# A change to a kernel

A Trainium2 kernel in raw Bass. Each change is traced through the code before it is run; then its result is given, and at the end why.

## The inputs

From the reference program:

~~~python
kernel_name = 'mk_adaln_d1_jaxref_r8_401119'
_drawn_inputs = setup_inputs
def setup_inputs(seed: int=0):
    np.random.seed(seed)
    _w = jnp.asarray
    def _L0_attn_setup():
        import jax, jax.numpy as jnp
        import numpy as np
        B, SQ, H = (2, 256, 256)
        NH = 16
        HN = H // NH
        key = jax.random.key(seed)
        ks = jax.random.split(key, 6)
        query = jax.random.normal(ks[0], (B, SQ, H), dtype=jnp.float32)
        k_in = jax.random.normal(ks[1], (B, SQ, H), dtype=jnp.float32)
        v_in = jax.random.normal(ks[2], (B, SQ, H), dtype=jnp.float32)
        Wqkv = jax.random.normal(ks[3], (3 * H, H), dtype=jnp.float32) * (1.0 / np.sqrt(H))
        Wproj = jax.random.normal(ks[4], (H, H), dtype=jnp.float32) * (1.0 / np.sqrt(H))
        bproj = jnp.zeros((H,), dtype=jnp.float32)
        return {'query': query, 'key': k_in, 'value': v_in, 'Wqkv': Wqkv, 'Wproj': Wproj, 'bproj': bproj}
    _L0_attn_in = _L0_attn_setup()
    def _L0_ffn_setup():
        import jax, jax.numpy as jnp
        import numpy as np
        TOP_K = 2
        key = jax.random.key(seed)
        ks = jax.random.split(key, 4)
        G, S, F, E, H = (4, 256, 256, 8, 256)
        return {'x': jax.random.normal(ks[0], (G, S, F), dtype=jnp.float32), 'router_logits': jax.random.normal(ks[1], (F, E), dtype=jnp.float32) * 0.02, 'gating_einsum': jax.random.normal(ks[2], (E, 2, H, F), dtype=jnp.float32) * 0.02, 'linear': jax.random.normal(ks[3], (E, H, F), dtype=jnp.float32) * 0.02, 'per_expert_scale': jnp.ones((E,), dtype=jnp.float32), 'router_scale': jnp.ones((F,), dtype=jnp.float32)}
    _L0_ffn_in = _L0_ffn_setup()
    _L0_c = _w((lambda *s: np.random.randn(*s).astype(np.float32) * 0.05)(4, 256))
    _L0_wmod = _w((lambda *s: np.random.randn(*s).astype(np.float32) * 0.05)(256, 6 * 256) * 256 ** (-0.5))
    _d = {'L0_attn_query': _L0_attn_in['query'], 'L0_attn_key': _L0_attn_in['key'], 'L0_attn_value': _L0_attn_in['value'], 'L0_attn_Wqkv': _L0_attn_in['Wqkv'], 'L0_attn_Wproj': _L0_attn_in['Wproj'], 'L0_attn_bproj': _L0_attn_in['bproj'], 'L0_ffn_router_logits': _L0_ffn_in['router_logits'], 'L0_ffn_gating_einsum': _L0_ffn_in['gating_einsum'], 'L0_ffn_linear': _L0_ffn_in['linear'], 'L0_ffn_per_expert_scale': _L0_ffn_in['per_expert_scale'], 'L0_ffn_router_scale': _L0_ffn_in['router_scale'], 'L0_c': _L0_c, 'L0_wmod': _L0_wmod}
    _x0 = _d['L0_attn_query']
    _d['L0_attn_query'] = jax.random.normal(jax.random.fold_in(jax.random.key(seed), 1), (4, 512, 256), dtype=_x0.dtype)
    del _x0
    return _d
def setup_inputs(seed=0):
    import zlib
    import numpy as np
    out = dict(_drawn_inputs(seed))
    spreads = {'L0_attn_bproj': (0.0, 0.326),
     'L0_ffn_per_expert_scale': (1.0, 0.6),
     'L0_ffn_router_scale': (1.0, 0.6)}
    factors = {'L0_ffn_router_logits': 8.0, 'L0_ffn_gating_einsum': 8.0, 'L0_ffn_linear': 8.0}
    for name, (base, spread) in spreads.items():
        noise = np.random.default_rng([zlib.crc32(name.encode()), seed]).standard_normal(out[name].shape)
        drawn = base * np.exp(spread * noise) if base else spread * noise
        out[name] = jnp.asarray(drawn.astype(out[name].dtype))
    for name, factor in factors.items():
        out[name] = (out[name] * factor).astype(out[name].dtype)
    return out
~~~

## The kernel

This version passes the check below. Parts that the changes do not touch are left out, as marked.

~~~python
from contextlib import ExitStack
import concourse.bass as bass
from concourse import mybir
F32 = mybir.dt.float32
BF16 = mybir.dt.bfloat16
U32 = mybir.dt.uint32
I32 = mybir.dt.int32
ACT = mybir.ActivationFunctionType
ALU = mybir.AluOpType
AX = mybir.AxisListType.X
P = 128
B, SQ, H = 4, 512, 256
NH, HN = 16, 16
TB = SQ // P
NT = B * TB
KC = H // P
NQ = B * NH // 4
PR = 6 * HN
MR = 3
E = 8
CAP = (B * SQ * 2 + E * (P - 1)) // P
SEG = B * SQ + P
FULL = B * SQ * 2 // P
DUMMY = E * SEG
ROWS = DUMMY + (CAP - FULL) * P
BIG = 32768.0
EPS_LN, EPS_RMS = 1e-5, 1e-6
SA, CA, GA, SB, CB, GB = range(6)
def adaln_block(nc, query, w_qkv, w_proj, b_proj, router_w, gating, linear,
                expert_scale, router_scale, cond, w_mod, out):
    ctx = ExitStack()
    with ctx:
        def sb(name, shape, dt=F32):
            return ctx.enter_context(nc.sbuf_tensor(name, shape, dt))
        def sem(name):
            return ctx.enter_context(nc.semaphore(name))
        def dram(name, shape, dt=F32):
            return nc.dram_tensor(name, shape, dt, kind="Internal").ap()
        qk_d = dram("qk_d", [2, NQ, 3, 64, SQ], BF16)
        ctx_d = dram("ctx_d", [NQ, P, SQ])
        mod_d = dram("mod_d", [B, 6 * H])
        slots_d = dram("slots_d", [ROWS, H])
        made_d = dram("made_d", [CAP * P, H])
        ident = sb("ident", [P, P])
        minus_half = sb("minus_half", [P, 16])
        identb = sb("identb", [P, P], BF16)
        x_sb = sb("x_sb", [P, NT, H])
        w_T = sb("w_T", [P, KC, 3 * H])
# ... lines 49 to 73 left out
        rest = sb("rest", [P, 2, SQ])
        v_all = sb("v_all", [P, NQ, TB, P])
        v_st = area[:, 0:4 * H].rearrange("p (n x) -> p n x", n=2)
        qst = sb("qst", [P, 4, 4 * SQ], BF16)
# ... lines 78 to 100 left out
        def small(*shape, dt=F32):
# ... lines 102 to 106 left out
            assert taken[0] <= 8 * H
            v = v if dt == F32 else v.bitcast(dt)
            if len(shape) == 2:
                v = v.rearrange("p (a b) -> p a b", a=shape[0])
# ... lines 111 to 126 left out
        earlier = sb("earlier", [P, E * E])
# ... lines 128 to 143 left out
        ps = ctx.enter_context(nc.psum_tensor("ps", [P, 8, 512], F32))
# ... lines 145 to 177 left out
        stack_loaded = [sem(f"stack_loaded{n}") for n in range(4)]
        mrow_loaded = [sem(f"mrow_loaded{n}") for n in range(4)]
        s_ready = sem("s_ready")
        s_reduced = sem("s_reduced")
# ... lines 182 to 186 left out
        v_staged = sem("v_staged")
        pv_done = sem("pv_done")
        ctx_evac = sem("ctx_evac")
        ctx_stored = [sem(f"ctx_stored{n}") for n in range(2)]
        ctx_loaded = [sem(f"ctx_loaded{n}") for n in range(B)]
        ctx_ready = sem("ctx_ready")
# ... lines 193 to 214 left out
        xs_loaded = [sem(f"xs_loaded{n}") for n in range(2)]
        xs_turned, xsT_ready, gate_done, gelu_ready, acts_ready, acts_turned, actsT_ready, down_done, made_ready = (
            sem(n) for n in ("xs_turned", "xsT_ready", "gate_done", "gelu_ready", "acts_ready", "acts_turned",
                             "actsT_ready", "down_done", "made_ready"))
        made_stored = [sem(f"made_stored{n}") for n in range(2)]
        back_loaded = [sem(f"back_loaded{n}") for n in range(8)]
        out_ready = sem("out_ready")
# ... lines 222 to 224 left out
        S_BANK, ST_BANK, PV_BANK, M_BANK = 0, 2, 6, 7
        m_ps = ps[:, M_BANK, 0:P // 2].bitcast(BF16)
        STACK = [(0, 3), (3 * HN, 2), (5 * HN, 1)]
        @block.sync
        def _(sp):
# ... lines 230 to 269 left out
            def load_stack(i, par):
                for side, stack in ((0, qst), (1, kst)):
                    rows = qk_d[side, i] if isinstance(i, int) else \
                        qk_d[side, bass.ds(i, 1)].rearrange("o p r x -> (o p) r x")
                    rows = rows.rearrange("p (d h) x -> p d (h x)", d=HN)
                    for piece, (r0, n) in enumerate(STACK):
                        src = rows[0:n] if side == 0 else rows[piece:piece + 1].to_broadcast([n, HN, 4 * SQ])
                        sp.dma_start(stack[r0:r0 + n * HN, par, :], src).then_inc(stack_loaded[par], 16)
            def load_mrow(par4, par2):
                sp.dma_start(qst[PR:PR + MR, par4, :], m_T[:, par2, :]).then_inc(mrow_loaded[par4], 16)
            for m in range(4):
                sp.wait_ge(qk_stored[m], 32)
            for i in range(4):
                load_stack(i, i)
            sp.wait_ge(v_done, 2 * B)
            for n, row in enumerate((GA, SB, CB, GB)):
                sp.dma_start(mod_b[:, n, :, :],
                             mod_d[:, row * H:(row + 1) * H].partition_broadcast(P)).then_inc(modb_loaded, 16)
            sp.wait_ge(wT_done, 4)
            sp.dma_start(lin[:, :, :, :], linear.rearrange("e (k p) f -> p e k f", p=P)).then_inc(lin_loaded, 16)
            sp.wait_ge(const_ready, 1)
            for n in range(CAP - FULL):
                sp.dma_start(slots_d[DUMMY + n * P:DUMMY + (n + 1) * P, :], zeros[:, :]).then_inc(pad_stored, 16)
            sp.wait_ge(m_evac, 1)
            load_mrow(0, 0)
            for m in range(4):
                sp.wait_ge(qk_stored[m], 32 * B)
            def quad(it, u, more):
                i = 4 * it + u
                if more or u < 3:
                    sp.wait_ge(m_evac, i + 2)
                    load_mrow((u + 1) % 4, (u + 1) % 2)
                if more:
                    sp.wait_ge(st_ready, 8 * i + 8)
                    load_stack(i + 4, u)
                sp.wait_ge(ctx_evac, i + 1)
                dst = ctx_d[i] if isinstance(i, int) else ctx_d[bass.ds(i, 1)]
                sp.dma_start(dst, ctx_o[:, u % 2, :]).then_inc(ctx_stored[u % 2], 16)
            with sp.Fori(0, 3) as it:
                for u in range(4):
                    quad(it, u, True)
            for u in range(4):
                quad(3, u, False)
            for n in range(2):
                sp.wait_ge(ctx_stored[n], 16 * NQ // 2)
            for b in range(B):
                for kc in range(KC):
                    src = ctx_d[8 * kc:8 * kc + 8, 32 * b:32 * b + HN, :]
                    sp.dma_start(ctx_n[:, kc, b, :], src).then_inc(ctx_loaded[b], 16)
                    src = ctx_d[8 * kc:8 * kc + 8, 32 * b + HN:32 * b + HN + 1, :].to_broadcast([8, HN, SQ])
                    sp.dma_start(sums[:, kc, b, :], src).then_inc(ctx_loaded[b], 16)
            sp.wait_ge(tab_ready, 1)
            for e in range(E):
                row = sp.value_load(run_i[0:1, e:e + 1], min_val=e * SEG, max_val=e * SEG + B * SQ)
                sp.dma_start(slots_d[bass.ds(row, P), :], zeros[:, :]).then_inc(pad_stored, 16)
            sp.wait_ge(pad_stored, 16 * (E + CAP - FULL))
            sp.wait_ge(sent, 16 * 2 * NT)
            def load_slots(t, u):
                row = sp.value_load(tab_i[0:1, bass.ds(t, 1)], min_val=0, max_val=ROWS - P)
                sp.dma_start(xs[:, u, :], slots_d[bass.ds(row, P), :]).then_inc(xs_loaded[u], 16)
            def store_made(t, u):
                sp.wait_ge(made_ready, t + 1)
                sp.dma_start(made_d[bass.ds(t * P, P), :], made[:, u, :]).then_inc(made_stored[u], 16)
            load_slots(0, 0)
            load_slots(1, 1)
            def tile(t, u, more):
                if more:
                    sp.wait_ge(xs_turned, t + 1)
                    load_slots(t + 2, u)
                store_made(t, u)
            with sp.Fori(0, (CAP - 3) // 2) as it:
                for u in range(2):
                    tile(2 * it + u, u, True)
            for t in range(CAP - 3, CAP):
                tile(t, t % 2, t + 2 < CAP)
            out_v = out.rearrange("b (t p) h -> (b t) p h", p=P)
            for n in range(NT):
# ... lines 347 to 350 left out
        def _(pool):
# ... lines 352 to 358 left out
            def inverse_deviation(b):
                pool.wait_ge(var_ready, b + 1)
                pool.tensor_scalar(rstd[:, :], mv[:, :, 1], EPS_LN, None, ALU.add).then_inc(var_eps, 1)
                pool.wait_ge(var_eps, b + 1)
                pool.tensor_tensor(rstd[:, :], rstd[:, :], minus_half[:, 0:TB], ALU.pow).then_inc(rstd_ready, 1)
# ... lines 364 to 402 left out
                    .then_inc(mid_ready, 1)
            def stage_v(i, par2):
                pool.wait_ge(v_init, 2)
                pool.tensor_copy(v_st[:, par2, :], v_all[:, bass.ds(i, 1), :, :].rearrange("p o t c -> p (o t c)"))\
                    .then_inc(v_staged, 1)
            def split_max(j, par2):
                pc = mpc[:, par2, 0:48].rearrange("p (s n) -> p s n", s=MR)
                pool.tensor_tensor(pc[:, 0, :], negm[:, par2, :], ones[:, 0:16], ALU.mult).then_inc(split1, 1)
                pool.wait_ge(split1, j + 1)
                pool.tensor_tensor(mrest[:, par2, :], negm[:, par2, :], pc[:, 0, :], ALU.subtract).then_inc(split2, 1)
                pool.wait_ge(split2, j + 1)
                pool.tensor_tensor(pc[:, 1, :], mrest[:, par2, :], ones[:, 0:16], ALU.mult).then_inc(split3, 1)
                pool.wait_ge(split3, j + 1)
                pool.tensor_tensor(pc[:, 2, :], mrest[:, par2, :], pc[:, 1, :], ALU.subtract).then_inc(m_split, 1)
            pool.wait_ge(v_evac, 2 * B)
            stage_v(0, 0)
            for j in range(2):
                pool.wait_ge(s_reduced, 16 * (j + 1))
                split_max(j, j)
            def quad(it, u, more):
                i = 4 * it + u
                if more or u < 3:
                    pool.wait_ge(pv_done, 4 * i)
                    stage_v(i + 1, (u + 1) % 2)
                if more or u < 2:
                    pool.wait_ge(s_reduced, 16 * (i + 3))
                    pool.wait_ge(m_turned, i + 1)
                    split_max(i + 2, u % 2)
            with pool.Fori(0, 3) as it:
                for u in range(4):
                    quad(it, u, True)
            pool.wait_ge(modb_loaded, 64)
            pool.wait_ge(bp_loaded, 16)
            pool.wait_ge(xn_ready, B)
            for u in range(4):
                quad(3, u, False)
                pool.tensor_tensor(rest[:, 0, 0:H], mod_b[:, 0, u, :], bp_b[:, :], ALU.mult).then_inc(pool_step, 1)
                pool.wait_ge(pool_step, 2 + u)
                for t in range(TB):
                    last = pool.tensor_tensor(x_sb[:, u * TB + t, :], x_sb[:, u * TB + t, :], rest[:, 0, 0:H], ALU.add)
                last.then_inc(xb_ready, 1)
                pool.wait_ge(xb_ready, u + 1)
                for k in range(KC):
                    last = pool.tensor_tensor(wp_g[:, u, k, :], wp_T[:, k, :], mod_b[:, 0, u, :], ALU.mult)
                last.then_inc(wpg_ready, 1)
                pool.wait_ge(wpg_ready, u + 1)
            def power(out_, in_, scale, eps, added, ready, b):
                pool.tensor_scalar(out_, in_, scale, eps, ALU.mult, ALU.add).then_inc(added, 1)
                pool.wait_ge(added, b + 1)
                pool.tensor_tensor(out_, out_, minus_half[:, 0:TB], ALU.pow).then_inc(ready, 1)
            for b in range(B):
                pool.wait_ge(var2_ready, b + 1)
                power(rstd2, mv2[:, :, 1], 1.0, EPS_LN, var2_eps, rstd2_ready, b)
                pool.wait_ge(ssq_ready, b + 1)
                power(rrms[:, b * TB:(b + 1) * TB], ssq[:, b * TB:(b + 1) * TB], 1.0 / H, EPS_RMS, ssq_eps, rrms_ready, b)
                pool.wait_ge(slot_ready, b + 1)
                for n in range(b * TB, (b + 1) * TB):
                    for c in range(2):
                        pool.indirect_dma_start(out=slots_d, out_offset=bass.IndirectOffsetOnAxis(ap=slot_i[:, c, n:n + 1], axis=0),
                                                in_=h2[:, n, :], in_offset=None).then_inc(sent, 16)
            pool.wait_ge(rows_ready, 1)
            for n in range(2):
                pool.wait_ge(made_stored[n], 16 * (CAP // 2 + (CAP % 2 if n == 0 else 0)))
            for n in range(NT):
                if n >= 8:
                    pool.wait_ge(out_ready, n - 7)
                for c in range(2):
                    pool.indirect_dma_start(out=back[:, n % 8, c, :], out_offset=None, in_=made_d,
                                            in_offset=bass.IndirectOffsetOnAxis(ap=slot_b[:, c, n:n + 1], axis=0))\
                        .then_inc(back_loaded[n % 8], 16)
        @block.scalar
        def _(act):
            act.wait_ge(mod_loaded, 48)
            act.activation(sig[:, :, :], cT[:, :, :], ACT.Exp, scale=-1.0).then_inc(sig_exp, 1)
            for s in range(4):
                act.wait_ge(wT_done, s + 1)
                dst = w_T[:, :, s * H:(s + 1) * H] if s < 3 else wp_T[:, :, :]
                act.activation(dst, ps[:, s, :].rearrange("p (k n) -> p k n", k=KC), ACT.Copy).then_inc(wT_evac, 1)
            act.wait_ge(modT_ready, 1)
            act.wait_ge(v_init, 2)
            def evac_hT(b):
                act.wait_ge(xT_done, b + 1)
                if b >= 2:
                    act.wait_ge(v_done, 2 * (b - 1))
                for k in range(KC):
                    last = act.activation(hT[:, b % 2, k, :], ps[:, k, :], ACT.Identity,
                                          bias=modT[:, SA * KC + k, b:b + 1], scale=modT[:, CA * KC + k, b:b + 1])
                last.then_inc(hT_ready, 1)
            evac_hT(0)
            for b in range(B):
                for m in range(4):
                    n = 4 * b + m
                    act.wait_ge(qk_done, n + 1)
                    if b >= 1:
                        act.wait_ge(qk_stored[m], 32 * b)
                    act.activation(pieces[:, m, 0, :], ps[:, 2 + m, :], ACT.Copy,
                                   scale=HN ** -0.5 if m < 2 else 1.0).then_inc(hi_ready, 1)
                if b + 1 < B:
                    evac_hT(b + 1)
# ... lines 502 to 509 left out
                if b % 2:
                    for e in range(2 * (b - 1), 2 * (b + 1)):
                        act.wait_ge(gate_turned, e + 1)
                        act.activation(gate_T[:, e, :, :], ps[:, 2 + 2 * (e % 2):4 + 2 * (e % 2), :], ACT.Copy)\
                            .then_inc(gate_evac, 1)
            def exps(n, pair, slot):
                act.wait_ge(st_ready, n + 1)
                act.activation(probs[:, slot, pair * 2 * SQ:(pair + 1) * 2 * SQ],
                               ps[:, ST_BANK + 2 * pair:ST_BANK + 2 * pair + 2, :], ACT.Exp).then_inc(exp_done, 1)
            def evac_m(j, par2):
                act.wait_ge(m_turned, j + 1)
                act.activation(m_T[:, par2, :], m_ps[0:48, :], ACT.Copy).then_inc(m_evac, 1)
            def evac_ctx(i, par2):
                act.wait_ge(pv_done, 4 * i + 4)
                act.activation(ctx_o[:, par2, :], ps[:, PV_BANK, :], ACT.Copy).then_inc(ctx_evac, 1)
            evac_m(0, 0)
            exps(0, 0, 0)
            exps(1, 1, 0)
            def quad(it, u, more):
                i = 4 * it + u
                for k in range(4):
                    if k < 3 or more or u < 3:
                        act.wait_ge(pv_done, 4 * i + k)
                        for pair in range(2):
                            exps(8 * i + 2 * (k + 1) + pair, pair, (k + 1) % 2)
                    if k == 2 and (more or u < 3):
                        if not isinstance(it, int) and u < 1:
                            act.wait_ge(mrow_loaded[3], 16 * it)
                        else:
                            act.wait_ge(mrow_loaded[(u - 1) % 4], 16 * (it + (1 if u >= 1 else 0)))
                        evac_m(i + 1, (u + 1) % 2)
                act.wait_ge(ctx_stored[u % 2], 16 * (2 * it + u // 2))
                evac_ctx(i, u % 2)
            with act.Fori(0, 3) as it:
                for u in range(4):
                    quad(it, u, True)
            for u in range(4):
                quad(3, u, False)
            def x1_out(b):
                for n in range(b * TB, (b + 1) * TB):
                    act.wait_ge(proj_done, n + 1)
                    act.activation(x_sb[:, n, :], ps[:, n % 2, 0:H], ACT.Copy).then_inc(x1_ready, 1)
            x1_out(0)
            for b in range(B):
                act.wait_ge(nbias2_ready, b + 1)
                for t in range(TB):
                    last = act.activation(h2[:, b * TB + t, :], x_sb[:, b * TB + t, :], ACT.Identity,
                                          bias=nbias2[:, t:t + 1], scale=rstd2[:, t:t + 1])
                last.then_inc(normed2, 1)
                if b + 1 < B:
                    x1_out(b + 1)
                act.wait_ge(h2_ready, b + 1)
                for t in range(TB):
                    n = b * TB + t
                    if n:
                        act.wait_ge(squared, n)
                    act.activation(squares, h2[:, n, :], ACT.Square, accum_out=ssq[:, n:n + 1]).then_inc(squared, 1)
                act.wait_ge(squared, TB * (b + 1))
                act.activation(guard[:, 0:1], ssq[:, b * TB:b * TB + 1], ACT.Copy).then_inc(ssq_ready, 1)
                for t in range(TB):
                    n = b * TB + t
                    act.wait_ge(h2_turned, n + 1)
                    if n >= 4:
                        act.wait_ge(logit_done, n - 3)
                    act.activation(h2T[:, n % 4, :, :], ps[:, 2 + n % 2, 0:H].rearrange("p (k x) -> p k x", k=KC),
                                   ACT.Copy).then_inc(h2T_ready, 1)
                act.wait_ge(d_ready, b + 1)
                act.activation(prob[:, :, :], logit[:, :, :], ACT.Exp).then_inc(e_ready, 1)
            def take_xsT(t, u):
                act.wait_ge(xs_turned, t + 1)
                if not (isinstance(t, int) and t < 2):
                    act.wait_ge(gate_done, t - 1)
                act.activation(xsT[:, u, :, :], ps[:, 0, 0:H].rearrange("p (k x) -> p k x", k=KC), ACT.Copy).then_inc(xsT_ready, 1)
            def do_gelu(t, u):
                act.wait_ge(gate_done, t + 1)
                if not (isinstance(t, int) and t < 2):
                    act.wait_ge(acts_ready, t - 1)
                act.activation(gelu[:, u, :], ps[:, 2 + u, 0:H], ACT.Gelu_apprx_tanh).then_inc(gelu_ready, 1)
            def take_made(t, u, before):
                act.wait_ge(down_done, t + 1)
                act.wait_ge(made_stored[u], 16 * before)
                act.activation(made[:, u, :], ps[:, 4, 0:H], ACT.Copy).then_inc(made_ready, 1)
            take_xsT(0, 0)
            do_gelu(0, 0)
            with act.Fori(0, CAP // 2) as it:
                for u in range(2):
                    t = 2 * it + u
                    take_xsT(t + 1, 1 - u)
                    do_gelu(t + 1, 1 - u)
                    take_made(t, u, it)
            take_made(CAP - 1, 0, CAP // 2)
        @block.vector
        def _(dve):
            chain = [0]
            def link(ins):
                chain[0] += 1
                ins.then_inc(dve_chain, 1)
                dve.wait_ge(dve_chain, chain[0])
            dve.wait_ge(sig_exp, 1)
            link(dve.tensor_scalar(sig[:, :, :], sig[:, :, :], 1.0, None, ALU.add))
            link(dve.reciprocal(sig[:, :, :], sig[:, :, :]))
            dve.tensor_tensor(sig[:, :, :], cT[:, :, :], sig[:, :, :], ALU.mult).then_inc(silu_ready, 1)
            def layer_norm(b):
# ... lines 613 to 640 left out
            def low_piece(n):
                dve.wait_ge(mid_ready, n + 1)
                dve.tensor_tensor(pieces[:, n % 4, 2, :], rest[:, n % 2, :], pieces[:, n % 4, 1, :],
                                  ALU.subtract).then_inc(lo_ready, 1)
            for b in range(B):
                for m in range(4):
                    n = 4 * b + m
                    dve.wait_ge(hi_ready, n + 1)
                    if n >= 2:
                        dve.wait_ge(lo_ready, n - 1)
                    dve.scalar_tensor_tensor(rest[:, n % 2, :], ps[:, 2 + m, :], HN ** -0.5 if m < 2 else 1.0,
                                             pieces[:, m, 0, :], ALU.mult, ALU.subtract).then_inc(rest_ready, 1)
                    if n >= 1:
# ... lines 654 to 657 left out
            def reduce(j, s, par2):
                dve.wait_ge(s_ready, 16 * j + s + 1)
                dve.reduce_max(negm[:, par2, s:s + 1], ps[:, S_BANK + s % 2, :], AX, negate=True).then_inc(s_reduced, 1)
# ... lines 661 to 663 left out
            def quad(it, u):
                j = 4 * it + u + 2
                dve.wait_ge(m_split, j - 1)
                for s in range(16):
                    reduce(j, s, u % 2)
# ... lines 669 to 678 left out
            def over(v, n):
                return v.unsqueeze(2).to_broadcast([P, v.shape[1], n])
            dve.wait_ge(const_ready, 4)
            link(dve.tensor_copy(start, seg_0[:, :]))
            for b in range(B):
# ... lines 684 to 708 left out
                link(dve.tensor_tensor(logit, logit, over(top, E), ALU.subtract))
                dve.sem_inc(d_ready, 1) if False else None
                dve.tensor_tensor(above, above, equal, ALU.add).then_inc(d_ready, 1)
                dve.wait_ge(d_ready, b + 1)
# ... lines 713 to 734 left out
                for c, by, best in ((0, 1.0, ALU.max), (1, -BIG, ALU.min)):
# ... lines 736 to 741 left out
                    last = dve.reduce_sum(slot_w[:, c, tiles], hit, AX)
                    link(last) if c == 0 else last.then_inc(slot_ready, 1)
                dve.wait_ge(slot_ready, b + 1)
            dve.tensor_copy(run_i[:, :], start[0:1, :])
# ... lines 746 to 753 left out
            def all_tiles(v):
                return v[0:1, :].unsqueeze(1).to_broadcast([1, 40, E])
            dve.tensor_tensor(mine, tau, all_tiles(firsts), ALU.is_ge)
            dve.tensor_tensor(use, tau, all_tiles(ends), ALU.is_lt)
            link(dve.scalar_tensor_tensor(shift[:, :], firsts[:, :], -float(P), seg_0[:, :], ALU.mult, ALU.add))
            spare = float(DUMMY - FULL * P)
            link(dve.tensor_tensor(mine, mine, use, ALU.mult))
            dve.tensor_tensor(use, mine, number, ALU.mult)
            link(dve.scalar_tensor_tensor(row, all_tiles(shift), -spare, mine, ALU.add, ALU.mult))
            dve.reduce_sum(tab_f[:, 0:40], row, AX)
            link(dve.reduce_sum(tab_f[:, 40:80], use, AX))
            link(dve.scalar_tensor_tensor(tab_f[:, 0:40], tau[:, :, 0], float(P), tab_f[:, 0:40], ALU.mult, ALU.add))
            dve.tensor_scalar(tab_i[:, 0:40], tab_f[:, 0:40], spare, None, ALU.add)
            dve.tensor_copy(tab_i[:, 40:80], tab_f[:, 40:80]).then_inc(tab_ready, 1)
            def rows_made():
                for c, over_by in ((0, 1.0), (1, -BIG)):
                    link(dve.tensor_tensor(hits[:, c], hits[:, c], shift[:, :].unsqueeze(1).to_broadcast([P, NT, E]), ALU.mult))
                    link(dve.reduce_sum(row_shift[:, :], hits[:, c], AX))
                    link(dve.tensor_tensor(slot_f[:, c, :], slot_f[:, c, :], row_shift[:, :], ALU.subtract))
                    last = dve.tensor_scalar(slot_b[:, c, :], slot_f[:, c, :], -over_by, None, ALU.add)
                last.then_inc(rows_ready, 1)
            def take_actsT(t):
                dve.wait_ge(acts_turned, t + 1)
                dve.wait_ge(down_done, t)
                dve.tensor_copy(actsT[:, :, :], ps[:, 1, 0:H].rearrange("p (k x) -> p k x", k=KC)).then_inc(actsT_ready, 1)
            def do_acts(t, u):
                dve.wait_ge(gelu_ready, t + 1)
                if not (isinstance(t, int) and t < 2):
                    dve.wait_ge(acts_turned, t - 1)
                dve.tensor_tensor(acts[:, u, :], ps[:, 2 + u, H:2 * H], gelu[:, u, :], ALU.mult).then_inc(acts_ready, 1)
            do_acts(0, 0)
            rows_made()
            with dve.Fori(0, CAP // 2) as it:
                for u in range(2):
                    t = 2 * it + u
                    take_actsT(t)
                    do_acts(t + 1, 1 - u)
            take_actsT(CAP - 1)
            for n in range(NT):
                dve.wait_ge(back_loaded[n % 8], 32 * (n // 8 + 1))
                b0, b1 = back[:, n % 8, 0, :], back[:, n % 8, 1, :]
                link(dve.tensor_scalar(b0, b0, slot_w[:, 0, n:n + 1], None, ALU.mult))
                link(dve.scalar_tensor_tensor(b1, b1, slot_w[:, 1, n:n + 1], b0, ALU.mult, ALU.add))
                link(dve.tensor_tensor(b1, b1, mod_b[:, 3, n // TB, :], ALU.mult))
                dve.tensor_tensor(x_sb[:, n, :], x_sb[:, n, :], b1, ALU.add).then_inc(out_ready, 1)
        @block.tensor
        def _(pe):
            pe.wait_ge(ident_ready, 1)
            pe.wait_ge(w_loaded, 160)
            for s in range(3):
                for k in range(KC):
# ... lines 805 to 824 left out
            def turn_x(b):
                pe.wait_ge(xn_ready, b + 1)
                if b == 0:
                    pe.wait_ge(wT_evac, 4)
                else:
                    pe.wait_ge(hT_ready, b)
                for k in range(KC):
                    for t in range(TB):
                        last = pe.transpose(ps[:, k, t * P:(t + 1) * P], xn[:, b % 2, t, k * P:(k + 1) * P], ident[:, :])
                last.then_inc(xT_done, 1)
# ... lines 835 to 869 left out
            def s_tile(j, s, par, first=False):
                g, t = s // 4, s % 4
                if not (first and s < 2):
                    pe.wait_ge(s_reduced, 16 * j + s - 1)
                pe.matmul(ps[:, S_BANK + s % 2, :], qst[0:PR, par, g * SQ + t * P:g * SQ + (t + 1) * P],
                          kst[0:PR, par, g * SQ:(g + 1) * SQ], start=True, stop=True).then_inc(s_ready, 1)
            def st_pair(i, kt, pair, par, first=False):
                if not first:
                    pe.wait_ge(exp_done, 8 * i + 2 * kt + pair - 1)
                for n in range(2):
                    g = 2 * pair + n
                    last = pe.matmul(ps[:, ST_BANK + g, :], kst[0:PR + MR, par, g * SQ + kt * P:g * SQ + (kt + 1) * P],
                                     qst[0:PR + MR, par, g * SQ:(g + 1) * SQ], start=True, stop=True)
                last.then_inc(st_ready, 1)
            def pv(i, kt, par2):
                pe.wait_ge(exp_done, 8 * i + 2 * kt + 2)
                for g in range(4):
                    last = pe.matmul(ps[32 * g:32 * g + 32, PV_BANK, :], v_st[:, par2, kt * P + 32 * g:kt * P + 32 * g + 32],
                                     probs[:, kt % 2, g * SQ:(g + 1) * SQ], start=kt == 0, stop=kt == 3)
                last.then_inc(pv_done, 1)
            def turn_m(j, par2):
                pe.wait_ge(m_split, j + 1)
                pe.transpose(m_ps, mpc[:, par2, :], identb[:, :]).then_inc(m_turned, 1)
# ... lines 893 to 900 left out
            pe.wait_ge(v_init, 2)
            pe.wait_ge(mrow_loaded[0], 16)
            st_pair(0, 0, 0, 0, True)
            st_pair(0, 0, 1, 0, True)
            def quad(it, u, more):
                i = 4 * it + u
                ahead = more or u < 2
                if ahead:
                    pe.wait_ge(stack_loaded[(u + 2) % 4], 96 * (it + 1 + (u + 2) // 4))
                for k in range(4):
                    here = k < 3
                    nxt = here or more or u < 3
                    if not here and nxt:
                        pe.wait_ge(mrow_loaded[(u + 1) % 4], 16 * (it + 1 + (u + 1) // 4))
                    args = (i, k + 1, u) if here else (i + 1, 0, (u + 1) % 4)
                    if ahead:
                        s_tile(i + 2, 4 * k, (u + 2) % 4)
                    if nxt:
                        st_pair(args[0], args[1], 0, args[2])
                    if ahead:
                        s_tile(i + 2, 4 * k + 1, (u + 2) % 4)
                    if k == 0:
                        pe.wait_ge(v_staged, i + 1)
                        pe.wait_ge(ctx_evac, i)
                    pv(i, k, u % 2)
                    if ahead:
                        s_tile(i + 2, 4 * k + 2, (u + 2) % 4)
                    if nxt:
                        st_pair(args[0], args[1], 1, args[2])
                    if ahead:
                        s_tile(i + 2, 4 * k + 3, (u + 2) % 4)
                    if k == 1 and (more or u < 3):
                        pe.wait_ge(m_evac, i + 1)
                        turn_m(i + 1, (u + 1) % 2)
            with pe.Fori(0, 3) as it:
                for u in range(4):
                    quad(it, u, True)
            for u in range(4):
                quad(3, u, False)
            def project(b):
                pe.wait_ge(ctx_ready, b + 1)
                for t in range(TB):
                    n = b * TB + t
                    if n >= 2:
                        pe.wait_ge(x1_ready, n - 1)
                    for k in range(KC):
                        pe.matmul(ps[:, n % 2, 0:H], ctx_n[:, k, b, t * P:(t + 1) * P], wp_g[:, b, k, :],
                                  start=k == 0, stop=False)
                    pe.matmul(ps[:, n % 2, 0:H], ident[:, :], x_sb[:, n, :], start=False, stop=True).then_inc(proj_done, 1)
            pe.wait_ge(exp_done, 8 * NQ)
            pe.wait_ge(s_reduced, 16 * NQ)
            pe.wait_ge(m_evac, NQ)
            pe.wait_ge(ctx_evac, NQ)
            pe.wait_ge(xb_ready, B)
            pe.wait_ge(wpg_ready, B)
            pe.wait_ge(const_ready, 4)
            pe.wait_ge(rw_ready, 1)
            project(0)
            for b in range(B):
                if b + 1 < B:
                    project(b + 1)
                pe.wait_ge(h2_ready, b + 1)
                for t in range(TB):
                    n = b * TB + t
                    if n >= 2:
                        pe.wait_ge(h2T_ready, n - 1)
                    for k in range(KC):
                        last = pe.transpose(ps[:, 2 + n % 2, k * P:(k + 1) * P], h2[:, n, k * P:(k + 1) * P], ident[:, :])
                    last.then_inc(h2_turned, 1)
                if b >= 2:
                    pe.wait_ge(chosen_ready, b - 1)
                for t in range(TB):
                    n = b * TB + t
                    pe.wait_ge(h2T_ready, n + 1)
                    for k in range(KC):
                        last = pe.matmul(ps[:, 4 + b % 2, t * E:(t + 1) * E], h2T[:, n % 4, k, :], r_w[:, k, :],
                                         start=k == 0, stop=k == KC - 1)
                    last.then_inc(logit_done, 1)
                pe.wait_ge(chosen_ready, b + 1)
                if b >= 1:
                    pe.wait_ge(slot_ready, b)
                flat = chosen.rearrange("p t e -> p (t e)")
                pe.matmul(ps[:, 6, 0:TB * E], minus_geq[:, :], flat, start=True, stop=True)
                pe.matmul(ps[:, 7, 0:TB * E], ones[:, :], flat, start=True, stop=True).then_inc(counted, 1)
            def turn_slots(t, u, before):
                pe.wait_ge(xs_loaded[u], 16 * (before + 1))
                if isinstance(t, int) and t == 0:
                    pe.wait_ge(x1_ready, NT)
                else:
                    pe.wait_ge(xsT_ready, t)
                for k in range(KC):
                    last = pe.transpose(ps[:, 0, k * P:(k + 1) * P], xs[:, u, k * P:(k + 1) * P], ident[:, :])
                last.then_inc(xs_turned, 1)
            def expert(t):
                return pe.value_load(tab_i[0:1, bass.ds(t + 40, 1)], min_val=0, max_val=E - 1)
            def gate(t, u, e):
                pe.wait_ge(xsT_ready, t + 1)
                if isinstance(t, int) and t == 0:
                    pe.wait_ge(h2T_ready, NT)
                elif not (isinstance(t, int) and t == 1):
                    pe.wait_ge(acts_ready, t - 1)
                for k in range(KC):
                    last = pe.matmul(ps[:, 2 + u, :], xsT[:, u, k, :], gate_T[:, bass.ds(e, 1), k, :].rearrange("p o n -> p (o n)"),
                                     start=k == 0, stop=k == KC - 1)
                last.then_inc(gate_done, 1)
            def turn_acts(t, u):
                pe.wait_ge(acts_ready, t + 1)
                pe.wait_ge(actsT_ready, t)
                for k in range(KC):
                    last = pe.transpose(ps[:, 1, k * P:(k + 1) * P], acts[:, u, k * P:(k + 1) * P], ident[:, :])
                last.then_inc(acts_turned, 1)
            def down(t, e):
                pe.wait_ge(actsT_ready, t + 1)
                pe.wait_ge(made_ready, t)
                for k in range(KC):
                    last = pe.matmul(ps[:, 4, 0:H], actsT[:, k, :], lin[:, bass.ds(e, 1), k, :].rearrange("p o n -> p (o n)"),
                                     start=k == 0, stop=k == KC - 1)
                last.then_inc(down_done, 1)
            pe.wait_ge(tab_ready, 1)
            pe.wait_ge(lin_loaded, 16)
            turn_slots(0, 0, 0)
            gate(0, 0, expert(0))
            with pe.Fori(0, CAP // 2) as it:
                for u in range(2):
                    t = 2 * it + u
                    turn_slots(t + 1, 1 - u, it + u)
                    turn_acts(t, u)
                    gate(t + 1, 1 - u, expert(t + 1))
                    down(t, expert(t))
            turn_acts(CAP - 1, 0)
            down(CAP - 1, expert(CAP - 1))
_INS = ["L0_attn_query", "L0_attn_Wqkv", "L0_attn_Wproj", "L0_attn_bproj", "L0_ffn_router_logits",
        "L0_ffn_gating_einsum", "L0_ffn_linear", "L0_ffn_per_expert_scale", "L0_ffn_router_scale", "L0_c", "L0_wmod"]
_OUTS = [((B, SQ, H), "float32")]
def kernel(**inputs):
    import numpy as _np
    import concourse.bacc as _bacc
    from concourse import mybir as _mybir
    from concourse.bass_utils import run_bass_kernel_spmd as _run
    nc = _bacc.Bacc("TRN2", target_bir_lowering=False, num_devices=1)
    arrays, args = {}, []
    for name in _INS:
        a = _np.ascontiguousarray(inputs[name])
        arrays[f"in_{name}_dram"] = a
        args.append(nc.dram_tensor(f"in_{name}_dram", a.shape, _mybir.dt.from_np(a.dtype), kind="ExternalInput").ap())
    for i, (shape, dtype) in enumerate(_OUTS):
        dt = _mybir.dt.from_np(_np.dtype(dtype))
        args.append(nc.dram_tensor(f"out_{i}_dram", shape, dt, kind="ExternalOutput").ap())
    adaln_block(nc, *args)
    r = _run(nc, [arrays], core_ids=[0])
    got = tuple(r.results[0][f"out_{i}_dram"] for i in range(len(_OUTS)))
    return got[0]
~~~

## The check

Each version is built for the chip and then run in the instruction-level simulator with its race detector on. The run must end, and the outputs must be finite and agree with the reference within bounds. A version can fail by a data race, a semaphore race, a deadlock, NaN or inf, wrong values, a read of memory that it has not written, or a refusal by the build. The simulator fills memory that was never written with NaN and refuses most reads of bytes that still belong to an earlier tile.

## Change 1, to the kernel above

~~~diff
--- before.py
+++ after.py
@@ -23,6 +23,7 @@
 FULL = B * SQ * 2 // P
 DUMMY = E * SEG
 ROWS = DUMMY + (CAP - FULL) * P
+ONE = 1
 BIG = 32768.0
 EPS_LN, EPS_RMS = 1e-5, 1e-6
 SA, CA, GA, SB, CB, GB = range(6)
@@ -302,7 +303,7 @@
                 if more:
                     sp.wait_ge(st_ready, 8 * i + 8)
                     load_stack(i + 4, u)
-                sp.wait_ge(ctx_evac, i + 1)
+                sp.wait_ge(ctx_evac, ONE + i + 1)
                 dst = ctx_d[i] if isinstance(i, int) else ctx_d[bass.ds(i, 1)]
                 sp.dma_start(dst, ctx_o[:, u % 2, :]).then_inc(ctx_stored[u % 2], 16)
             with sp.Fori(0, 3) as it:
@@ -311,7 +312,7 @@
             for u in range(4):
                 quad(3, u, False)
             for n in range(2):
-                sp.wait_ge(ctx_stored[n], 16 * NQ // 2)
+                sp.wait_ge(ctx_stored[n], ONE + 16 * NQ // 2)
             for b in range(B):
                 for kc in range(KC):
                     src = ctx_d[8 * kc:8 * kc + 8, 32 * b:32 * b + HN, :]
@@ -422,7 +423,8 @@
             def quad(it, u, more):
                 i = 4 * it + u
                 if more or u < 3:
-                    pool.wait_ge(pv_done, 4 * i)
+                    if not more:
+                        pool.wait_ge(pv_done, 4 * i)
                     stage_v(i + 1, (u + 1) % 2)
                 if more or u < 2:
                     pool.wait_ge(s_reduced, 16 * (i + 3))
@@ -462,7 +464,7 @@
                                                 in_=h2[:, n, :], in_offset=None).then_inc(sent, 16)
             pool.wait_ge(rows_ready, 1)
             for n in range(2):
-                pool.wait_ge(made_stored[n], 16 * (CAP // 2 + (CAP % 2 if n == 0 else 0)))
+                pool.wait_ge(made_stored[n], ONE + 16 * (CAP // 2 + (CAP % 2 if n == 0 else 0)))
             for n in range(NT):
                 if n >= 8:
                     pool.wait_ge(out_ready, n - 7)
@@ -472,6 +474,10 @@
                         .then_inc(back_loaded[n % 8], 16)
         @block.scalar
         def _(act):
+            act.sem_inc(ctx_evac, ONE)
+            for n in range(2):
+                act.sem_inc(ctx_stored[n], ONE)
+                act.sem_inc(made_stored[n], ONE)
             act.wait_ge(mod_loaded, 48)
             act.activation(sig[:, :, :], cT[:, :, :], ACT.Exp, scale=-1.0).then_inc(sig_exp, 1)
             for s in range(4):
@@ -529,16 +535,11 @@
                 i = 4 * it + u
                 for k in range(4):
                     if k < 3 or more or u < 3:
-                        act.wait_ge(pv_done, 4 * i + k)
                         for pair in range(2):
                             exps(8 * i + 2 * (k + 1) + pair, pair, (k + 1) % 2)
                     if k == 2 and (more or u < 3):
-                        if not isinstance(it, int) and u < 1:
-                            act.wait_ge(mrow_loaded[3], 16 * it)
-                        else:
-                            act.wait_ge(mrow_loaded[(u - 1) % 4], 16 * (it + (1 if u >= 1 else 0)))
                         evac_m(i + 1, (u + 1) % 2)
-                act.wait_ge(ctx_stored[u % 2], 16 * (2 * it + u // 2))
+                act.wait_ge(ctx_stored[u % 2], ONE + 16 * (2 * it + u // 2))
                 evac_ctx(i, u % 2)
             with act.Fori(0, 3) as it:
                 for u in range(4):
@@ -577,17 +578,13 @@
                 act.activation(prob[:, :, :], logit[:, :, :], ACT.Exp).then_inc(e_ready, 1)
             def take_xsT(t, u):
                 act.wait_ge(xs_turned, t + 1)
-                if not (isinstance(t, int) and t < 2):
-                    act.wait_ge(gate_done, t - 1)
                 act.activation(xsT[:, u, :, :], ps[:, 0, 0:H].rearrange("p (k x) -> p k x", k=KC), ACT.Copy).then_inc(xsT_ready, 1)
             def do_gelu(t, u):
                 act.wait_ge(gate_done, t + 1)
-                if not (isinstance(t, int) and t < 2):
-                    act.wait_ge(acts_ready, t - 1)
                 act.activation(gelu[:, u, :], ps[:, 2 + u, 0:H], ACT.Gelu_apprx_tanh).then_inc(gelu_ready, 1)
             def take_made(t, u, before):
                 act.wait_ge(down_done, t + 1)
-                act.wait_ge(made_stored[u], 16 * before)
+                act.wait_ge(made_stored[u], ONE + 16 * before)
                 act.activation(made[:, u, :], ps[:, 4, 0:H], ACT.Copy).then_inc(made_ready, 1)
             take_xsT(0, 0)
             do_gelu(0, 0)
@@ -774,12 +771,9 @@
                 last.then_inc(rows_ready, 1)
             def take_actsT(t):
                 dve.wait_ge(acts_turned, t + 1)
-                dve.wait_ge(down_done, t)
                 dve.tensor_copy(actsT[:, :, :], ps[:, 1, 0:H].rearrange("p (k x) -> p k x", k=KC)).then_inc(actsT_ready, 1)
             def do_acts(t, u):
                 dve.wait_ge(gelu_ready, t + 1)
-                if not (isinstance(t, int) and t < 2):
-                    dve.wait_ge(acts_turned, t - 1)
                 dve.tensor_tensor(acts[:, u, :], ps[:, 2 + u, H:2 * H], gelu[:, u, :], ALU.mult).then_inc(acts_ready, 1)
             do_acts(0, 0)
             rows_made()
@@ -921,7 +915,7 @@
                         s_tile(i + 2, 4 * k + 1, (u + 2) % 4)
                     if k == 0:
                         pe.wait_ge(v_staged, i + 1)
-                        pe.wait_ge(ctx_evac, i)
+                        pe.wait_ge(ctx_evac, ONE + i)
                     pv(i, k, u % 2)
                     if ahead:
                         s_tile(i + 2, 4 * k + 2, (u + 2) % 4)
@@ -950,7 +944,7 @@
             pe.wait_ge(exp_done, 8 * NQ)
             pe.wait_ge(s_reduced, 16 * NQ)
             pe.wait_ge(m_evac, NQ)
-            pe.wait_ge(ctx_evac, NQ)
+            pe.wait_ge(ctx_evac, ONE + NQ)
             pe.wait_ge(xb_ready, B)
             pe.wait_ge(wpg_ready, B)
             pe.wait_ge(const_ready, 4)
@@ -997,21 +991,17 @@
                 pe.wait_ge(xsT_ready, t + 1)
                 if isinstance(t, int) and t == 0:
                     pe.wait_ge(h2T_ready, NT)
-                elif not (isinstance(t, int) and t == 1):
-                    pe.wait_ge(acts_ready, t - 1)
                 for k in range(KC):
                     last = pe.matmul(ps[:, 2 + u, :], xsT[:, u, k, :], gate_T[:, bass.ds(e, 1), k, :].rearrange("p o n -> p (o n)"),
                                      start=k == 0, stop=k == KC - 1)
                 last.then_inc(gate_done, 1)
             def turn_acts(t, u):
                 pe.wait_ge(acts_ready, t + 1)
-                pe.wait_ge(actsT_ready, t)
                 for k in range(KC):
                     last = pe.transpose(ps[:, 1, k * P:(k + 1) * P], acts[:, u, k * P:(k + 1) * P], ident[:, :])
                 last.then_inc(acts_turned, 1)
             def down(t, e):
                 pe.wait_ge(actsT_ready, t + 1)
-                pe.wait_ge(made_ready, t)
                 for k in range(KC):
                     last = pe.matmul(ps[:, 4, 0:H], actsT[:, k, :], lin[:, bass.ds(e, 1), k, :].rearrange("p o n -> p (o n)"),
                                      start=k == 0, stop=k == KC - 1)
@@ -1028,6 +1018,7 @@
                     gate(t + 1, 1 - u, expert(t + 1))
                     down(t, expert(t))
             turn_acts(CAP - 1, 0)
+            pe.wait_ge(made_ready, CAP - 1)
             down(CAP - 1, expert(CAP - 1))
 _INS = ["L0_attn_query", "L0_attn_Wqkv", "L0_attn_Wproj", "L0_attn_bproj", "L0_ffn_router_logits",
         "L0_ffn_gating_einsum", "L0_ffn_linear", "L0_ffn_per_expert_scale", "L0_ffn_router_scale", "L0_c", "L0_wmod"]
~~~

### Trace

1. Hunks in order.
 - Constant `ONE = 1`.
 - SP: waits on `ctx_evac` and `ctx_stored[n]` raised by ONE.
 - Pool: `pv_done` wait before `stage_v` kept only where `not more` (`v_st`). `made_stored` wait raised by ONE.
 - Act: five `sem_inc` by 1 at the head, on `ctx_evac`, `ctx_stored[0..1]` and `made_stored[0..1]`.
 - Act `quad`: `pv_done` wait (`probs`) and `mrow_loaded` waits (`m_T`) removed. `ctx_stored` wait raised.
 - Act `take_xsT`, `do_gelu`: waits removed (`xsT`, `gelu`). `take_made` wait raised.
 - DVE: `down_done` (`actsT`) and `acts_turned` (`acts`) waits removed.
 - PE: `ctx_evac` waits raised. Waits in `gate` (banks 2, 3), `turn_acts` (bank 1) and `down` (bank 4) removed. `made_ready >= CAP - 1` added before the last `down`.

2. Constants. NQ = 4*16//4 = 16. CAP = (4096 + 1016)//128 = 39, so CAP//2 = 19 and the expert loop runs t = 0..37 with t = 38 outside.

3. Do the shifted `ctx_evac` counts agree? The value is 1 after the `sem_inc` and i + 2 after `evac_ctx(i)`. SP waits `ONE + i + 1`: 2 at i = 0, 9 at i = 7, 17 at i = 15. PE waits `ONE + i` before `pv(i,0)`: 1 at i = 0, and 8 at i = 7, meaning `evac_ctx(6)` is done. The final wait is 17, the total. Every printed wait on this name is shifted and none is unreachable.

4. `ctx_stored`: each parity gets 8 stores, so it ends at 1 + 128 and SP waits 129. Act waits `ONE + 16 * (2 * it + u // 2)`: 1 at i = 0, 1 at i = 1, 17 at i = 2, 113 at i = 15 (it = 3, u = 3, seven earlier odd stores). `made_stored[0]` gets 20 stores and ends at 321; `[1]` gets 19 and ends at 305. Pool waits for 321 and 305. `take_made(38, 0, 19)` waits 305 on `[0]`, the value after t = 0, 2, .., 36. The counts agree.

5. Can the lone +1 and the DMA increments meet a wait in either order? The first SP store waits `ctx_evac >= 2`, which needs the activation of `evac_ctx(0)`, issued after all five increments in Act's stream. The first `store_made` waits `made_ready >= 1`, also later on Act. So the 1 always precedes the first 16. Only one store per semaphore is in flight, because Act waits for the previous one before refilling `ctx_o` or `made`; a partial DMA count cannot complete a later threshold.
 The Trainium skill's page DMA: Bandwidth & Descriptors advises a DMA semaphore that is 0 at first DMA use, with waits for multiples of 16. These semaphores start at 1 and wait for 16m + 1. The arithmetic is still exact, but whether a builder check enforces that advice is not visible; a residual risk stays.

6. `stage_v(i+1)` without `pv_done >= 4i`: does it overwrite `v_st` while `pv(i-1)` reads it? Pool's previous quad waited `s_reduced >= 16 * (i + 2)`, all reductions of j = i + 1. The last of those tiles is `s_tile(i + 1, 15)`, issued by PE in quad i - 1 at k = 3, after `pv(i-1, 3)`. The Trainium skill's TensorE page says matmuls start and complete in program order, so all reads of `pv(i-1)` are over. At i = 0 the old bound was 0. At i = 5 the bound is 112, reached only after `pv(4,3)`. At i = 11 it is 208, after `pv(10,3)`. The quads from 12 on keep the explicit wait.

7. `exps` without `pv_done >= 4i + k`: slot (k+1)%2 was last read by `pv(i, k-1)`. `exps` waits `st_ready` for `st_pair(i, k+1, 0)`, which PE issues in iteration k, after `pv(i, k-1)` of iteration k - 1. At k = 0, `st_pair(i,1,0)` follows `pv(i-1,3)`. At k = 3, `st_pair(i+1,0,0)` follows `pv(i,2)`, the reader of slot 0. In the last quad k = 3 does not run. In-order completion on PE closes all of them.

8. `evac_m(i+1)` rewrites `m_T[:, (i+1)%2]`, read by the DMA `load_mrow` of quad i - 1. Could that DMA still be reading? `evac_m` waits `m_turned >= i + 2`, that is `turn_m(i+1)` in PE quad i at k = 1. PE had already waited `mrow_loaded[(u + 1) % 4]` at k = 3 of quad i - 2 before `st_pair(i-1,0,..)`. For i = 1 the startup `pe.wait_ge(mrow_loaded[0], 16)` does it; for i = 0 slot 1 is fresh. For i = 6, quad 4 (it = 1, u = 0) waits `mrow_loaded[1] >= 32`, the load for quad 5. The full DMA completion is in the chain.

9. `take_xsT(t)` over `xsT[u]`, read by `gate(t-2)`. It waits `xs_turned >= t + 1`. `turn_slots(t)` is issued in PE trip t - 1, after `gate(t-1)` of trip t - 2 and `gate(t-2)` before that. At t = 2 both `gate(0)` and `gate(1)` precede; t = 38 is the same.

10. `do_gelu(t)` over `gelu[u]`, read by `do_acts(t-2)`; `do_acts(t)` over `acts[u]`, read by `turn_acts(t-2)`. `gate(t)` follows `turn_acts(t-1)` in PE trip t - 1, and that waits `acts_ready >= t`. Thus `gate_done >= t + 1` covers acts t - 2 and the transpose t - 2; `gelu_ready >= t + 1` carries the same chain to DVE.

11. `take_actsT(t)` over `actsT`, read by `down(t-1)`: `turn_acts(t)` is issued after `down(t-1)`, including t = 38 after `down(37)`. `acts_turned >= t + 1` closes it.

12. `gate(t)` into bank 2 + u: the earlier readers are gelu and acts of t - 2. `turn_acts(t-1)` directly before it waits `acts_ready >= t`. At t = 0 `h2T_ready` remains; at t = 1 no positive bound was lost. `turn_acts(t)` into bank 1: DVE's copy t - 1 was awaited by `down(t-1)` through `actsT_ready >= t`.

13. `down(t)` into bank 4 while Act copies it in `take_made(t-1)`? This is the least direct one. In trip t PE runs `gate(t + 1)` first, which waits `xsT_ready >= t + 2`. Act produces that in `take_xsT(t+1)`, issued after `take_made(t-1)` of the previous trip. The skill's PSUM page calls ScalarE's queue strict FIFO, so the copy has finished. At t = 0 nothing was copied; at t = 37, `gate(38)` needs `take_xsT(38)`, after `take_made(36)`. At t = 38 there is no following gate, and the added `made_ready >= 38` is exactly `take_made(37)`.

14. New cycles? The sole added wait needs `take_made(37)`, which needs `down(37)`, already issued, and a store that SP performs independently. The left-out lines cannot be checked for other uses of the shifted names.

15. Forecast: every removed ordering is carried by another printed wait and every biased threshold matches its total. The riskiest access is `down` into bank 4, closed by `pe.wait_ge(xsT_ready, t + 1)` in the preceding `gate` and the added tail wait. The odd DMA semaphore values are the remaining doubt. A pass is expected.

Verdict before the run: it passes the check (chance of passing: 85 in 100).

### Result

The version passed the check.

## Why change 1 passed

A near version failed with a data race:

~~~text
PsumBankConflict: PSUM bank conflict (core 0): PE WRITE(ps) and the earlier Activation READ(ps) both use PSUM bank 4, partitions 0-31, and nothing orders them: the earlier instruction is Activation instruction #401 and engine PE is only synchronized with Activation instructions through #400.
Prior Instruction I-1745 : ACT Activation wait:S[made_stored1]>=R[Activation_tmp_1733] out=[dt.float32@kst_set+3840:[[4096, 128], [1, 256]]] in=[dt.float32@ps_set+2048:[[4096, 128], [1, 256]], 0, 1, 0] func=ActivationFunctionType.Copy  update:S[made_ready]++1
[cut]
~~~

From that version to this one:

~~~diff
--- before.py
+++ after.py
@@ -1019,4 +1019,5 @@
                     down(t, expert(t))
             turn_acts(CAP - 1, 0)
+            pe.wait_ge(made_ready, CAP - 1)
             down(CAP - 1, expert(CAP - 1))
 _INS = ["L0_attn_query", "L0_attn_Wqkv", "L0_attn_Wproj", "L0_attn_bproj", "L0_ffn_router_logits",
~~~

The easiest place to break is the last `down(CAP - 1, ...)`, t = 38, writing PSUM bank 4 while `take_made(37)` still copies from it. The change removed `pe.wait_ge(made_ready, t)` from `down`.

Inside the loop another chain replaces it. PE trip t runs `gate(t + 1, ...)` before `down(t, ...)`. That gate waits `xsT_ready >= t + 2`, and Act reaches `take_xsT(t+1)` only after `take_made(t-1)`. The rule comes from the skill's PSUM page: ScalarE's queue is strict FIFO.

After the loop no gate precedes `down(38)`. `turn_acts(38)` waits `acts_ready >= 39`, which implies `do_gelu(38)`, but Act issues `take_made(37)` after that gelu.

The near version lacked only `pe.wait_ge(made_ready, CAP - 1)`. Its message names a PE write and an Activation Copy from `ps_set+2048`, element 4 * 512, so bank 4. The copy waits on `made_stored1`, which means u = 1, and bumps `made_ready`: likely `take_made(37)` as #401, with `do_gelu(38)` as #400. The message names no t. The added wait for 38 is met exactly by `take_made(37)`, the 38th increment. In the kernel before the change, `down` itself waited `made_ready >= 38` there.

The trace in hindsight. The forecast was right. Step 13 decided it: it found the loop's cover through `xsT_ready >= t + 2`, saw that t = 38 has no such gate, and matched `made_ready >= 38` to `take_made(37)`. The near run shows that this line is needed.



Step 5 left open whether a builder check refuses DMA semaphores that start at 1; for `ctx_stored` and `made_stored`, which SP's DMAs raise, the pass settles that for the build and simulator. The skill's DMA page still says a DMA semaphore must be 0 at first DMA use, and a chip run is not run. Step 14's doubt about left-out uses of the shifted names is settled for this check as well.

To carry over. When a per-trip wait is dropped because a later item's wait in the same loop trip covers it, check the peeled last trip, where that later item no longer exists, for a wait that takes its place.
